# First version of the fused cross-attention and gated sparse-FFN megakernel: five hand-synchronised engine streams, with pairs of batches software-pipelined across first, loop and last plans

A Trainium2 kernel in raw Bass, reviewed for correctness before it was run.

## The reference

~~~python
import numpy as np
import jax
import jax.numpy as jnp
def _softmax(x, axis=-1):
    return jax.nn.softmax(x, axis=axis)
def _gelu(x):
    return jax.nn.gelu(x, approximate=True)
def _silu(x):
    return jax.nn.silu(x)
def _sigmoid(x):
    return jax.nn.sigmoid(x)
def _layernorm(x, axis=-1, eps=1e-05):
    m = jnp.mean(x, axis=axis, keepdims=True)
    v = jnp.var(x, axis=axis, keepdims=True)
    return (x - m) / jnp.sqrt(v + eps)
def _scatter_add(tgt, idx, src, axis=0):
    return tgt.at[idx].add(src)
def _segment_sum(src, seg, n):
    return jax.ops.segment_sum(src, seg, n)
kernel_name = 'mk_flamingo_gated_d1_seqx_r8_aa1519'
def setup_inputs(seed: int=0):
    np.random.seed(seed)
    _w = jnp.asarray
    def _rec_inputs():
        import jax
        import jax.numpy as jnp
        _rk = jax.random.key(seed)
        x = 7.22e-05 + 1 * jax.random.normal(jax.random.fold_in(_rk, 1), (32, 64, 512), jnp.float32)
        _lenS = 64 - jax.random.randint(jax.random.fold_in(_rk, 7), (32,), 0, max(1, 64 // 4) + 1, jnp.int32)
        _lenS2 = 64 - jax.random.randint(jax.random.fold_in(_rk, 8), (32,), 0, max(1, 64 // 4) + 1, jnp.int32)
        _ctx_4096P = jax.random.normal(jax.random.fold_in(_rk, 11), (32, 16, 512), jnp.float32)
        _ctx_4096c = jax.random.dirichlet(jax.random.fold_in(_rk, 511), 0.3 * jnp.ones((16,), jnp.float32), (32, 64))
        _ctx_4096t = jnp.einsum('bsk,bkd->bsd', _ctx_4096c, _ctx_4096P)
        _ctx_4096t = _ctx_4096t * jax.lax.rsqrt(jnp.mean(jnp.square(_ctx_4096t)) + 1e-12) * 0.953939
        ctx_4096 = 4.13588e-05 + 0.999923 * (_ctx_4096t + 0.3 * jax.random.normal(jax.random.fold_in(_rk, 611), (32, 64, 512), jnp.float32))
        _g = jax.random.normal(jax.random.fold_in(_rk, 9001), (2, 1), jnp.float32)
        _g = jnp.sign(_g) * jnp.maximum(jnp.abs(_g), 1.0) + (_g == 0) * 1.0
        g_xattn = _g[0]
        g_ffn = _g[1]
        return (x, ctx_4096, g_xattn, g_ffn)
    x, ctx_4096, g_xattn, g_ffn = _rec_inputs()
    def _L0_xattn_setup():
        import jax, jax.numpy as jnp
        import numpy as np
        B, C, N = (4, 64, 512)
        CH = C // 2
        key = jax.random.key(seed)
        ks = jax.random.split(key, 10)
        s = 1.0 / np.sqrt(C)
        return {'Q': jax.random.normal(ks[0], (B, C, N), dtype=jnp.float32), 'K': jax.random.normal(ks[1], (B, C, N), dtype=jnp.float32), 'V': jax.random.normal(ks[2], (B, C, N), dtype=jnp.float32), 'Wq': jax.random.normal(ks[3], (CH, C), dtype=jnp.float32) * s, 'bq': jax.random.normal(ks[4], (CH,), dtype=jnp.float32) * s, 'Wk': jax.random.normal(ks[5], (CH, C), dtype=jnp.float32) * s, 'bk': jax.random.normal(ks[6], (CH,), dtype=jnp.float32) * s, 'Wv': jax.random.normal(ks[7], (C, C), dtype=jnp.float32) * s, 'bv': jax.random.normal(ks[8], (C,), dtype=jnp.float32) * s, 'gamma': jnp.full((1,), 0.5, dtype=jnp.float32)}
    _L0_xattn_all = _L0_xattn_setup()
    _L0_xattn_in = {k: v for k, v in _L0_xattn_all.items() if k in ('Wq', 'bq', 'Wk', 'bk', 'Wv', 'bv', 'gamma')}
    del _L0_xattn_all
    def _L0_ffn_setup():
        import jax, jax.numpy as jnp
        import numpy as np
        DIM = 512
        INTER = 1792
        SPARSITY = 32
        RANK = 16
        key = jax.random.key(seed)
        ks = jax.random.split(key, 5)
        B, T = (32, 1)
        x = jax.random.normal(ks[0], (B, T, DIM), dtype=jnp.float32)
        c1_w = jax.random.normal(ks[1], (RANK, DIM), dtype=jnp.float32) * (1.0 / np.sqrt(DIM))
        c2_w = jax.random.normal(ks[2], (INTER, RANK), dtype=jnp.float32) * (1.0 / np.sqrt(RANK))
        w1 = jax.random.normal(ks[3], (INTER, DIM), dtype=jnp.float32) * (1.0 / np.sqrt(DIM))
        w2t = jax.random.normal(ks[4], (INTER, DIM), dtype=jnp.float32) * (1.0 / np.sqrt(INTER))
        return {'x': x, 'c1_w': c1_w, 'c2_w': c2_w, 'w1': w1, 'w2t': w2t}
    _L0_ffn_all = _L0_ffn_setup()
    _L0_ffn_in = {k: v for k, v in _L0_ffn_all.items() if k in ('c1_w', 'c2_w', 'w1', 'w2t')}
    del _L0_ffn_all
    return {'x': x, 'ctx_4096': ctx_4096, 'g_xattn': g_xattn, 'g_ffn': g_ffn, 'L0_xattn_Wq': _L0_xattn_in['Wq'], 'L0_xattn_bq': _L0_xattn_in['bq'], 'L0_xattn_Wk': _L0_xattn_in['Wk'], 'L0_xattn_bk': _L0_xattn_in['bk'], 'L0_xattn_Wv': _L0_xattn_in['Wv'], 'L0_xattn_bv': _L0_xattn_in['bv'], 'L0_xattn_gamma': _L0_xattn_in['gamma'], 'L0_ffn_c1_w': _L0_ffn_in['c1_w'], 'L0_ffn_c2_w': _L0_ffn_in['c2_w'], 'L0_ffn_w1': _L0_ffn_in['w1'], 'L0_ffn_w2t': _L0_ffn_in['w2t']}
def reference(x, ctx_4096, g_xattn, g_ffn, L0_xattn_Wq, L0_xattn_bq, L0_xattn_Wk, L0_xattn_bk, L0_xattn_Wv, L0_xattn_bv, L0_xattn_gamma, L0_ffn_c1_w, L0_ffn_c2_w, L0_ffn_w1, L0_ffn_w2t):
    import jax
    import jax.numpy as jnp
    def _L0_xattn_ref(Q, K, V, Wq, bq, Wk, bk, Wv, bv, gamma):
        import jax, jax.numpy as jnp
        import numpy as np
        B, C, N = (4, 64, 512)
        CH = C // 2
        q = jnp.einsum('oc,bcn->bon', Wq, Q) + bq[None, :, None]
        k = jnp.einsum('oc,bcn->bon', Wk, K) + bk[None, :, None]
        v = jnp.einsum('oc,bcn->bon', Wv, V) + bv[None, :, None]
        energy = jnp.einsum('bcn,bcm->bnm', q, k)
        attention = jax.nn.softmax(energy, axis=-1)
        out = jnp.einsum('bcm,bnm->bcn', v, attention)
        return gamma * out + V
    def _L0_ffn_ref(x, c1_w, c2_w, w1, w2t):
        import jax, jax.numpy as jnp
        import numpy as np
        DIM = 512
        INTER = 1792
        SPARSITY = 32
        RANK = 16
        B, T, M = x.shape
        xf = x.reshape(B * T, M)
        inter = xf @ c1_w.T @ c2_w.T
        n_blocks = INTER // SPARSITY
        blk = inter.reshape(B * T, n_blocks, SPARSITY)
        idx = jnp.argmax(blk, axis=-1) + jnp.arange(0, INTER, SPARSITY)
        w1_g = w1[idx]
        w2_g = w2t[idx]
        h = jax.nn.relu(jnp.einsum('bkm,bm->bk', w1_g, xf))
        out = jnp.einsum('bk,bkm->bm', h, w2_g)
        return out.reshape(B, T, M)
    x = x + jnp.tanh(g_xattn[0]) * _L0_xattn_ref(_layernorm(x, axis=-1), ctx_4096, ctx_4096, L0_xattn_Wq, L0_xattn_bq, L0_xattn_Wk, L0_xattn_bk, L0_xattn_Wv, L0_xattn_bv, L0_xattn_gamma)
    x = x + jnp.tanh(g_ffn[0]) * _L0_ffn_ref(_layernorm(x, axis=-1), L0_ffn_c1_w, L0_ffn_c2_w, L0_ffn_w1, L0_ffn_w2t)
    return x
_drawn_inputs = setup_inputs
def setup_inputs(seed=0):
    import zlib
    import numpy as np
    out = dict(_drawn_inputs(seed))
    spreads = {}
    factors = {}
    for name, (base, spread) in spreads.items():
        noise = np.random.default_rng([zlib.crc32(name.encode()), seed]).standard_normal(out[name].shape)
        drawn = base * np.exp(spread * noise) if base else spread * noise
        out[name] = jnp.asarray(drawn.astype(out[name].dtype))
    for name, factor in factors.items():
        out[name] = (out[name] * factor).astype(out[name].dtype)
    return out
~~~

## The kernel

A first version; none has passed the check yet.

The kernel runs the whole block for 16 pairs of batches: layer norm, cross-attention with hi/lo-split float32r operands, the tanh-gated residual, a second layer norm, the rank-16 block argmax and the selected FFN. Each engine walks the same step lists, `plan_first`, a three-trip `plan_loop` and `plan_last`, so the attention of one four-pair tile overlaps the FFN of the tile before it. The next pair's normalisation (`prep`) is issued one pair ahead, and its residual and mask one pair behind. Counting semaphores order every buffer, and weights are scaled by powers of two and split into fp16 halves during the first plan.

~~~python
from contextlib import ExitStack
import concourse.bass as bass
from concourse import mybir
F32 = mybir.dt.float32
F32R = mybir.dt.float32r
F16 = mybir.dt.float16
BF16 = mybir.dt.bfloat16
F8 = mybir.dt.float8e4
I32 = mybir.dt.int32
ALU = mybir.AluOpType
ACT = mybir.ActivationFunctionType
AX_X = mybir.AxisListType.X
RMAX = bass.bass_isa.ReduceOp.max
P = 128
B, C, N = 32, 64, 512
CH = C // 2
INTER, BLK, RANK = 1792, 32, 16
PAIRS = B // 2
TP = 4
TILES = PAIRS // TP
TOK = TP * P
NU = INTER // P
NC = N // P
MC = 4
MW = INTER // MC
EPS = 1e-5
SH_ROW = 96
BIG = 16384.0
W1_EXP = 3
W2_EXP = 10
RING = 3
USES = 24
def pair_items():
    return [("proj", 0, 0), ("proj", 0, 1), ("residual", -1, 0), ("ctx_t", 0, 0), ("energy", 0, 0), ("x2_t", -1, 0),
            ("energy", 0, 1), ("rank", -1, 0), ("shift", 0, 0), ("mask", -1, 0), ("handoff", 0, 0),
            ("probs", 0, 0), ("shift", 0, 1), ("weigh", 0, 0), ("prep", 1, 0), ("probs", 0, 1), ("weigh", 0, 1),
            ("attn_out", 0, 0)]
def spread(items, fillers):
    out, done = [], 0
    for n, item in enumerate(items):
        out.append(item)
        upto = len(fillers) * (n + 1) // len(items)
        out += fillers[done:upto]
        done = upto
    return out
def ffn_pieces():
    return [("units", u) for u in range(NU)] + [("down", j, h) for j in range(TP) for h in range(2)]
def weight_pieces():
    return [("w1", u) for u in range(NU)] + [("w2_max", u) for u in range(NU)] + [("w2_scale", 0)] + \
        [("w2", u) for u in range(NU)]
def plan_first():
    items = [("setup", 0, 0), ("prep", 0, 0)]
    for j in range(TP):
        for name, d, b in pair_items():
            if name == "handoff" or (j == 0 and d < 0):
                continue
            items.append((name, j + d, b))
    return spread(items, weight_pieces())
def plan_loop():
    items = []
    for j in range(TP):
        for name, d, b in pair_items():
            if name == "handoff" and j > 0:
                continue
            items.append((name, TP + j + d, b))
    at = items.index(("handoff", TP, 0)) + 1
    return items[:at] + spread(items[at:], ffn_pieces())
def plan_last():
    items = [(name, TP + d, b) for name, d, b in pair_items() if d < 0]
    return items + [("handoff", TP, 0)] + ffn_pieces()
def build(nc, x, ctx, w1, w2, wq, wk, wv, bq, bk, bv, c1, c2, scal, ident, tie, out):
    with ExitStack() as es:
        def sb(name, shape, dt):
            return es.enter_context(nc.sbuf_tensor(name, shape, dt))
        def sem(name):
            return es.enter_context(nc.semaphore(name))
        w1h, w1l = sb("w1h", [P, NC, INTER], F16), sb("w1l", [P, NC, INTER], F16)
        w2h, w2l = sb("w2h", [P, NU, N], F16), sb("w2l", [P, NU, N], F16)
        c1h, c1l = sb("c1h", [P, NC, P], F16), sb("c1l", [P, NC, P], F16)
        c2s = sb("c2s", [P, INTER], F32R)
        wqh, wql = sb("wqh", [P, P], F32R), sb("wql", [P, P], F32R)
        wkh, wkl = sb("wkh", [P, P], F32R), sb("wkl", [P, P], F32R)
        wvh, wvl = sb("wvh", [P, 2, P], F32R), sb("wvl", [P, 2, P], F32R)
        bqc, bkc, bvc = sb("bqc", [P, 1], F32), sb("bkc", [P, 1], F32), sb("bvc", [P, 1], F32)
        sc = sb("sc", [P, 3], F32)
        tanhs = sb("tanhs", [P, 2], F32)
        gbv = sb("gbv", [P, 1], F32)
        ffn_scale = sb("ffn_scale", [P, 1], F32)
        idf = sb("idf", [P, P], F32)
        idb = sb("idb", [P, P], BF16)
        tieb = sb("tieb", [P, P], BF16)
        neg_row, one_row = sb("neg_row", [1, P], BF16), sb("one_row", [1, TOK], BF16)
        half = sb("half", [P, 1], F32)
        rmax, rexp = sb("rmax", [P, NU + 1], F32), sb("rexp", [P, NU + 1], I32)
        rscale, rinv = sb("rscale", [P, NU + 1], I32), sb("rinv", [P, NU + 1], I32)
        w2max, w2q = sb("w2max", [P, NU], F32), sb("w2q", [P, NU], F32)
        gmax = sb("gmax", [P, 2], F32)
        gexp = sb("gexp", [P, 3], I32)
        w2scale = sb("w2scale", [P, NU], F32)
        xt, ct = sb("xt", [P, 2, N], F32), sb("ct", [P, 2, N], F32)
        xn = sb("xn", [P, N], F32)
        xh, xl = sb("xh", [P, N], F32R), sb("xl", [P, N], F32R)
        ch, cl = sb("ch", [P, N], F32R), sb("cl", [P, N], F32R)
        stat, mv, rstd = sb("stat", [P, 2, 6], F32), sb("mv", [P, 2, 2], F32), sb("rstd", [P, 2, 2], F32)
        qs, ks = sb("qs", [P, 2, N], F32R), sb("ks", [P, 2, N], F32R)
        vt = sb("vt", [P, 2, NC, P], F32R)
        nmax, ssum = sb("nmax", [P, 2, NC], F32), sb("ssum", [P, 2, NC], F32)
        lns, shf = sb("lns", [P, 2, NC], F32), sb("shf", [P, 2, NC], F32)
        shm = sb("shm", [P, NC, P], F32)
        ph, pl = sb("ph", [P, NC, N], F32R), sb("pl", [P, NC, N], F32R)
        pf = sb("pf", [P, 2, N], F32)
        uh, ul = sb("uh", [P, 2, N], F32R), sb("ul", [P, 2, N], F32R)
        att = sb("att", [P, N], F32)
        y = sb("y", [P, N], F32)
        ts = sb("ts", [P, P], F32R)
        bmax = sb("bmax", [P, 2, MW // BLK], F32)
        x2hn, x2ln = sb("x2hn", [P, NC, TOK], F16), sb("x2ln", [P, NC, TOK], F16)
        x2hc, x2lc = sb("x2hc", [P, NC, TOK], F16), sb("x2lc", [P, NC, TOK], F16)
        eqn, eqc = sb("eqn", [P, TP, INTER], F8), sb("eqc", [P, TP, INTER], F8)
        resn, resc = sb("resn", [P, TP, N], F32), sb("resc", [P, TP, N], F32)
        eqt = sb("eqt", [P, 2, TOK], BF16)
        hh, hl = sb("hh", [P, NU, TOK], F16), sb("hl", [P, NU, TOK], F16)
        ring = [es.enter_context(nc.psum_tensor(f"ring{i}", [P, N], F32)) for i in range(RING)]
        psU = es.enter_context(nc.psum_tensor("psU", [P, N], F32))
        psF = [es.enter_context(nc.psum_tensor(f"psF{i}", [P, N], F32)) for i in range(2)]
        psE = es.enter_context(nc.psum_tensor("psE", [P, N], F32))
        psM = es.enter_context(nc.psum_tensor("psM", [P, N], F32))
        s_small, s_x, s_w, s_out = sem("s_small"), [sem("s_x0"), sem("s_x1")], [sem(f"s_w{i}") for i in range(4)], sem("s_out")
        s_const, s_cast, s_tanh, s_c1pre, s_c1ps, s_c1hi, s_setup = (
            sem(n) for n in ("const", "cast", "tanh", "c1pre", "c1ps", "c1hi", "setup"))
        s_rs, s_wsc, s_wps, s_whi, s_wlo, s_free, s_gc, s_gall, s_w2hi, s_w2lo = (
            sem(n) for n in ("rs", "wsc", "wps", "whi", "wlo", "wfree", "gchain", "gall", "w2hi", "w2lo"))
        s_bn, s_pow, s_xn, s_hic, s_loc = (sem(n) for n in ("bn", "pow", "xn", "hic", "loc"))
        s_qkps, s_qkhi, s_qk = sem("qkps"), sem("qkhi"), sem("qk")
        s_ctps, s_cthi, s_vt = sem("ctps"), sem("cthi"), sem("vt")
        s_eps, s_emax, s_eexp = sem("eps"), sem("emax"), sem("eexp")
        s_ln, s_shc, s_shps, s_shin = sem("ln"), sem("shc"), sem("shps"), sem("shin")
        s_tps, s_thi, s_texp, s_pl, s_pv = sem("tps"), sem("thi"), sem("texp"), sem("pl"), sem("pv")
        s_uhi, s_u, s_ops, s_att, s_res = sem("uhi"), sem("u"), sem("ops"), sem("att"), sem("res")
        s_x2ps, s_x2hi, s_x2, s_rps, s_rhi, s_rank = (sem(n) for n in ("x2ps", "x2hi", "x2", "rps", "rhi", "rank"))
        s_mps, s_bmax, s_eq, s_hand = sem("mps"), sem("bmax"), sem("eq"), sem("hand")
        s_eqps, s_eqt, s_hps, s_hhi, s_h, s_dps, s_done = (
            sem(n) for n in ("eqps", "eqt", "hps", "hhi", "h", "dps", "done"))
        s_x2pow, s_rsum, s_rsn, s_x2n = sem("x2pow"), sem("rsum"), sem("rsn"), sem("x2n")
        hraw = hh.ap().rearrange("p u k -> p (u k)")[:, 0:2 * (5 * P + N)].bitcast(F32)
        NSMALL, NCAST = 11, 12
        block = es.enter_context(nc.Block())
        def wait(eng, s, value):
            if not isinstance(value, int) or value > 0:
                eng.wait_ge(s, value)
        def constant_wait(eng):
            eng.wait_ge(s_small, 16 * NSMALL)
        def walk(eng, steps):
            def go(plan, p0, t):
                for name, k, *rest in plan:
                    if name not in steps:
                        continue
                    if name in ("units", "down"):
                        steps[name](t, k, *rest)
                    elif name in ("w1", "w2_max", "w2_scale", "w2", "setup"):
                        steps[name](k)
                    elif name == "handoff":
                        steps[name](t)
                    else:
                        steps[name](p0 + k, k % TP, *rest)
            go(plan_first(), 0, 0)
            with eng.Fori(0, TILES - 1) as t:
                go(plan_loop(), TP * t, t)
            go(plan_last(), TP * (TILES - 1), TILES - 1)
        FREE = [(s_qk, 4, 1), (s_qk, 4, 2), (s_qk, 4, 3), (s_qk, 4, 4), (s_vt, 1, 1)]
        FREE += [(s_eexp, 8, n + 1) for n in range(8)] + [(s_shin, 2, 1)]
        FREE += [(s_texp, 8, n + 1) for n in range(4)] + [(s_shin, 2, 2)]
        FREE += [(s_texp, 8, n + 1) for n in range(4, 8)] + [(s_att, 1, 1)]
        Q0, CT0, E0, S0, T0, S1, T1, O0 = 0, 4, 5, 13, 14, 18, 19, 23
        @block.sync
        def _(eng):
            def load_pair(p, slot):
                eng.dma_start(xt[:, slot, :], x[p]).then_inc(s_x[slot], 16)
                eng.dma_start(ct[:, slot, :], ctx[p]).then_inc(s_x[slot], 16)
            wloads = [(w1, u) for u in range(NU)] + [(w2, u) for u in range(NU)] * 2
            def load_weights(n):
                if n < len(wloads):
                    src, u = wloads[n]
                    if n < 4:
                        eng.wait_ge(s_setup, 1)
                    else:
                        eng.wait_ge(s_free, n - 3)
                    eng.dma_start(resc[:, n % 4, :], src[u]).then_inc(s_w[n % 4], 16)
            def setup(_):
                load_pair(0, 0)
                eng.dma_start(hraw[:, 0:P], wq).then_inc(s_small, 16)
                eng.dma_start(hraw[:, P:2 * P], wk).then_inc(s_small, 16)
                eng.dma_start(hraw[:, 2 * P:4 * P], wv).then_inc(s_small, 16)
                eng.dma_start(hraw[:, 4 * P:5 * P], tie).then_inc(s_small, 16)
                eng.dma_start(idf[:, :], ident).then_inc(s_small, 16)
                eng.dma_start(bqc[:, :], bq).then_inc(s_small, 16)
                eng.dma_start(bkc[:, :], bk).then_inc(s_small, 16)
                eng.dma_start(bvc[:, :], bv).then_inc(s_small, 16)
                eng.dma_start(sc[:, :], scal).then_inc(s_small, 16)
                eng.dma_start(hraw[:, 5 * P:5 * P + N], c1).then_inc(s_small, 16)
                eng.dma_start(resc.ap().rearrange("p a b -> p (a b)")[:, 0:INTER], c2).then_inc(s_small, 16)
                load_pair(1, 1)
                for n in range(3):
                    load_weights(n)
            def residual(p, j, b):
                eng.wait_ge(s_rsn, p + 1)
                load_pair(p + 2, j % 2)
            def w_piece(kind):
                base = {"w1": 0, "w2_max": NU, "w2": 2 * NU}[kind]
                return lambda u: load_weights(base + u + 3)
            def down(t, j, h):
                if h == 1:
                    eng.wait_ge(s_done, TP * t + j + 1)
                    eng.dma_start(out[TP * t + j], resc[:, j, :]).then_inc(s_out, 16)
            steps = {"setup": setup, "residual": residual, "w1": w_piece("w1"), "w2_max": w_piece("w2_max"),
                     "w2": w_piece("w2"), "down": down}
            def go(plan, p0, t, last_pair):
                for name, k, *rest in plan:
                    if name == "residual":
                        if last_pair is None or k + 2 <= last_pair:
                            residual(p0 + k, k % TP, 0)
                    elif name == "down":
                        down(t, k, *rest)
                    elif name in steps:
                        steps[name](k)
            go(plan_first(), 0, 0, None)
            with eng.Fori(0, TILES - 2) as t:
                go(plan_loop(), TP * t, t, None)
            go(plan_loop(), TP * (TILES - 2), TILES - 2, 2 * TP - 1)
            go([s for s in plan_last() if s[0] != "residual"], TP * (TILES - 1), TILES - 1, None)
            eng.wait_ge(s_out, 16 * PAIRS)
        @block.gpsimd
        def _(eng):
            eng.memset(half[:, :], -0.5).then_inc(s_const, 1)
            eng.memset(neg_row[:, :], -BIG).then_inc(s_const, 1)
            eng.memset(one_row[:, :], 1.0).then_inc(s_const, 1)
            eng.memset(shm[:, :, :], 0.0).then_inc(s_const, 1)
            eng.wait_ge(s_const, 4)
            def prep(p, j, b):
                eng.wait_ge(s_bn, 3 * (p + 1))
                wait(eng, s_xn, 2 * p)
                eng.tensor_tensor(rstd[:, 0, 1:2], rstd[:, 0, 0:1], half[:, :], ALU.pow).then_inc(s_pow, 1)
                eng.wait_ge(s_hic, p + 1)
                wait(eng, s_qkps, 4 * p)
                eng.tensor_tensor(cl[:, :], ct[:, j % 2, :], ch[:, :].bitcast(F32), ALU.subtract).then_inc(s_loc, 1)
                eng.wait_ge(s_xn, 2 * p + 2)
                eng.tensor_tensor(xl[:, :], xn[:, :], xh[:, :].bitcast(F32), ALU.subtract).then_inc(s_loc, 1)
            def x2_t(p, j, b):
                eng.wait_ge(s_res, 3 * (p + 1))
                eng.tensor_tensor(rstd[:, 1, 1:2], rstd[:, 1, 0:1], half[:, :], ALU.pow).then_inc(s_x2pow, 1)
            def w2_scale(_):
                eng.wait_ge(s_gc, 2)
                eng.partition_all_reduce(gmax[:, 1:2], gmax[:, 0:1], P, RMAX).then_inc(s_gall, 1)
            def w2_low(u):
                n = 2 * NU + u
                eng.wait_ge(s_w2hi, 2 * (u + 1))
                eng.tensor_tensor(w2l[:, u, :], resc[:, n % 4, :], w2h[:, u, :], ALU.subtract).then_inc(s_free, 1)
            walk(eng, {"prep": prep, "x2_t": x2_t, "w2_scale": w2_scale, "w2": w2_low})
        @block.scalar
        def _(eng):
            act = eng.activation
            def setup(_):
                eng.wait_ge(s_small, 16 * NSMALL)
                act(tanhs[:, :], sc[:, 0:2], ACT.Tanh).then_inc(s_tanh, 1)
                eng.wait_ge(s_c1ps, 1)
                act(c1h[:, :, :], psE[:, :].rearrange("p (c r) -> p c r", c=NC), ACT.Copy).then_inc(s_c1hi, 1)
                eng.wait_ge(s_cast, NCAST)
            def proj(p, j, b):
                for i, (dst, bias) in enumerate(((qs, bqc), (ks, bkc))):
                    n = 2 * b + i
                    eng.wait_ge(s_qkps, 4 * p + n + 1)
                    wait(eng, s_tps, 8 * p - 4 + 4 * b)
                    act(dst[:, b, :], ring[(Q0 + n) % RING][:, :], ACT.Identity, bias=bias[:, 0:1]).then_inc(s_qkhi, 1)
            def ctx_t(p, j, b):
                eng.wait_ge(s_ctps, p + 1)
                wait(eng, s_pv, 8 * p)
                act(vt[:, :, :, 0:C], ring[CT0 % RING][:, :].rearrange("p (t b c) -> p b t c", t=NC, b=2),
                    ACT.Copy).then_inc(s_cthi, 1)
            def energy(p, j, b):
                for i in range(NC):
                    n = 4 * b + i
                    eng.wait_ge(s_emax, 8 * p + n + 1)
                    if i == 0:
                        wait(eng, s_ln, 2 * p - 1 + b)
                    bank = ring[(E0 + n) % RING]
                    act(bank[:, :], bank[:, :], ACT.Exp, bias=nmax[:, b, i:i + 1],
                        accum_out=ssum[:, b, i:i + 1]).then_inc(s_eexp, 1)
            def shift(p, j, b):
                eng.wait_ge(s_eexp, 8 * p + 4 * b + 4)
                wait(eng, s_shc, 6 * p - 3 + 3 * b)
                act(lns[:, b, :], ssum[:, b, :], ACT.Ln).then_inc(s_ln, 1)
                eng.wait_ge(s_shps, 2 * p + b + 1)
                bank = ring[(S0, S1)[b] % RING]
                act(qs[SH_ROW:P, b, :], bank[SH_ROW:P, :], ACT.Copy).then_inc(s_shin, 1)
            def probs(p, j, b):
                for i in range(NC):
                    n = 4 * b + i
                    bank = ring[((T0, T1)[b] + i) % RING]
                    eng.wait_ge(s_tps, 8 * p + n + 1)
                    wait(eng, s_pv, 8 * p + n - 3)
                    act(ph[:, i, :], bank[:, :], ACT.Exp).then_inc(s_thi, 1)
                    wait(eng, s_pl, 8 * p + n - 1)
                    act(pf[:, n % 2, :], bank[:, :], ACT.Exp).then_inc(s_texp, 1)
            def weigh(p, j, b):
                eng.wait_ge(s_pv, 8 * p + 4 * b + 4)
                wait(eng, s_ops, p)
                act(uh[:, b, :], psU[:, :], ACT.Copy).then_inc(s_uhi, 1)
            def attn_out(p, j, b):
                eng.wait_ge(s_ops, p + 1)
                wait(eng, s_rsn, p)
                act(att[:, :], ring[O0 % RING][:, :], ACT.Identity, bias=gbv[:, 0:1], scale=sc[:, 2:3]).then_inc(s_att, 1)
            def x2_t(p, j, b):
                eng.wait_ge(s_x2ps, p + 1)
                if not isinstance(p, int) or p >= TP:
                    eng.wait_ge(s_hand, 4 * (p // TP) if isinstance(p, int) else hand_of(p, j))
                act(x2hn[:, :, j * P:(j + 1) * P], psM[:, :].rearrange("p (c k) -> p c k", c=NC), ACT.Copy).then_inc(s_x2hi, 1)
            def hand_of(p, j):
                return p - j
            def w1_high(u):
                eng.wait_ge(s_wps, u + 1)
                act(w1h[:, :, u * P:(u + 1) * P], psF[u % 2][:, :].rearrange("p (c k) -> p c k", c=NC),
                    ACT.Copy).then_inc(s_whi, 1)
            def units(t, u):
                n = NU * t + u
                eng.wait_ge(s_eqps, n + 1)
                wait(eng, s_hps, NU * t + max(u - 1, 0))
                act(eqt[:, u % 2, :], psE[:, :], ACT.Copy).then_inc(s_eqt, 1)
                eng.wait_ge(s_hps, n + 1)
                if u == 0:
                    wait(eng, s_dps, TP * t)
                act(hh[:, u, :], psF[u % 2][:, :], ACT.Relu).then_inc(s_hhi, 1)
            walk(eng, {"setup": setup, "proj": proj, "ctx_t": ctx_t, "energy": energy, "shift": shift, "probs": probs,
                       "weigh": weigh, "attn_out": attn_out, "x2_t": x2_t, "w1": w1_high, "units": units})
        @block.vector
        def _(eng):
            def low(dst, full, high):
                return eng.tensor_tensor(dst, full, high, ALU.subtract)
            def scale_of(col, src, chain):
                eng.tensor_reduce(rmax[:, col:col + 1], src, AX_X, ALU.max, apply_absolute_value=True).then_inc(s_rs, 1)
                eng.wait_ge(s_rs, chain + 1)
                eng.tensor_scalar(rmax[:, col:col + 1], rmax[:, col:col + 1], 1e-30, None, ALU.max).then_inc(s_rs, 1)
                eng.wait_ge(s_rs, chain + 2)
                eng.tensor_scalar(rexp[:, col:col + 1], rmax[:, col:col + 1].bitcast(I32), 0x7F800000, None,
                                  ALU.bitwise_and).then_inc(s_rs, 1)
                eng.wait_ge(s_rs, chain + 3)
                eng.tensor_scalar(rscale[:, col:col + 1], rexp[:, col:col + 1], -1.0, float((254 + W1_EXP) << 23),
                                  ALU.mult, ALU.add).then_inc(s_rs, 1)
                eng.tensor_scalar(rinv[:, col:col + 1], rexp[:, col:col + 1], float(-(W1_EXP << 23)), None,
                                  ALU.add).then_inc(s_rs, 1)
                eng.wait_ge(s_rs, chain + 5)
            def setup(_):
                eng.wait_ge(s_small, 16 * NSMALL)
                cast = [(wqh[:, :], hraw[:, 0:P]), (wkh[:, :], hraw[:, P:2 * P]),
                        (wvh.ap().rearrange("p b k -> p (b k)"), hraw[:, 2 * P:4 * P]),
                        (tieb[:, :], hraw[:, 4 * P:5 * P]), (idb[:, :], idf[:, :]),
                        (c2s[:, :], resc.ap().rearrange("p a b -> p (a b)")[:, 0:INTER])]
                for dst, src in cast:
                    eng.tensor_copy(dst, src).then_inc(s_cast, 1)
                eng.wait_ge(s_cast, len(cast))
                low(wql[:, :], hraw[:, 0:P], wqh[:, :].bitcast(F32)).then_inc(s_cast, 1)
                low(wkl[:, :], hraw[:, P:2 * P], wkh[:, :].bitcast(F32)).then_inc(s_cast, 1)
                low(wvl.ap().rearrange("p b k -> p (b k)"), hraw[:, 2 * P:4 * P],
                    wvh.ap().rearrange("p b k -> p (b k)").bitcast(F32)).then_inc(s_cast, 1)
                eng.tensor_tensor(gbv[:, :], bvc[:, :], sc[:, 2:3], ALU.mult).then_inc(s_cast, 1)
                for r in (32, 96):
                    rows = slice(r, r + 32)
                    ins = low(c2s[rows, :], resc.ap().rearrange("p a b -> p (a b)")[rows, 0:INTER],
                              c2s[rows, :].bitcast(F32))
                    ins.then_inc(s_cast if r == 32 else s_setup, 1)
                raw = hraw[:, 5 * P:5 * P + N]
                scale_of(NU, raw, 0)
                eng.tensor_scalar(raw, raw, rscale[:, NU:NU + 1].bitcast(F32), None, ALU.mult).then_inc(s_c1pre, 1)
                eng.wait_ge(s_c1hi, 1)
                low(c1l[:, :, :], psE[:, :].rearrange("p (c r) -> p c r", c=NC), c1h[:, :, :]).then_inc(s_cast, 1)
            def prep(p, j, b):
                k = j % 2
                eng.wait_ge(s_x[k], 32 * (p // 2 + 1) if isinstance(p, int) else 16 * (p - k) + 32)
                eng.bn_stats(stat[:, 0, :], xt[:, k, :]).then_inc(s_bn, 1)
                wait(eng, s_qkps, 4 * p)
                wait(eng, s_loc, 2 * p)
                eng.tensor_copy(ch[:, :], ct[:, k, :]).then_inc(s_hic, 1)
                wait(eng, s_xn, 2 * p)
                constant_wait(eng)
                eng.wait_ge(s_bn, 3 * p + 1)
                eng.bn_aggr(mv[:, 0, :], stat[:, 0, :]).then_inc(s_bn, 1)
                eng.wait_ge(s_bn, 3 * p + 2)
                wait(eng, s_pow, p)
                eng.tensor_scalar(rstd[:, 0, 0:1], mv[:, 0, 1:2], EPS, None, ALU.add).then_inc(s_bn, 1)
                eng.wait_ge(s_pow, p + 1)
                eng.tensor_scalar(xn[:, :], xt[:, k, :], mv[:, 0, 0:1], rstd[:, 0, 1:2], ALU.subtract, ALU.mult).then_inc(s_xn, 1)
                eng.tensor_scalar(xh[:, :], xt[:, k, :], mv[:, 0, 0:1], rstd[:, 0, 1:2], ALU.subtract, ALU.mult).then_inc(s_xn, 1)
            def proj(p, j, b):
                for i, (dst, bias, row) in enumerate(((qs, bqc, 64), (ks, bkc, 32))):
                    n = 2 * b + i
                    rows = slice(row, row + 32)
                    eng.wait_ge(s_qkhi, 4 * p + n + 1)
                    eng.scalar_tensor_tensor(out=dst[rows, b, :], in0=ring[(Q0 + n) % RING][rows, :], scalar=bias[rows, 0:1],
                                             in1=dst[rows, b, :].bitcast(F32), op0=ALU.add, op1=ALU.subtract).then_inc(s_qk, 1)
            def ctx_t(p, j, b):
                eng.wait_ge(s_cthi, p + 1)
                wait(eng, s_pv, 8 * p)
                low(vt[:, :, :, C:P], ring[CT0 % RING][:, :].rearrange("p (t b c) -> p b t c", t=NC, b=2),
                    vt[:, :, :, 0:C].bitcast(F32)).then_inc(s_vt, 1)
            def energy(p, j, b):
                if True:
                    wait(eng, s_shc, 6 * p - 3 + 3 * b)
                for i in range(NC):
                    n = 4 * b + i
                    eng.wait_ge(s_eps, 8 * p + n + 1)
                    eng.tensor_reduce(nmax[:, b, i:i + 1], ring[(E0 + n) % RING][:, :], AX_X, ALU.max,
                                      negate=True).then_inc(s_emax, 1)
            def shift(p, j, b):
                eng.wait_ge(s_ln, 2 * p + b + 1)
                eng.wait_ge(s_emax, 8 * p + 4 * b + 4)
                wait(eng, s_shps, 2 * p + b)
                c = 6 * p + 3 * b
                eng.tensor_tensor(shm[:, :, SH_ROW].bitcast(F32R), nmax[:, b, :], lns[:, b, :], ALU.subtract).then_inc(s_shc, 1)
                eng.tensor_tensor(shf[:, b, :], nmax[:, b, :], lns[:, b, :], ALU.subtract).then_inc(s_shc, 1)
                eng.wait_ge(s_shc, c + 2)
                low(shm[:, :, SH_ROW + 1], shf[:, b, :], shm[:, :, SH_ROW]).then_inc(s_shc, 1)
            def probs(p, j, b):
                for i in range(NC):
                    n = 4 * b + i
                    eng.wait_ge(s_texp, 8 * p + n + 1)
                    wait(eng, s_pv, 8 * p + n - 3)
                    low(pl[:, i, :], pf[:, n % 2, :], ph[:, i, :].bitcast(F32)).then_inc(s_pl, 1)
            def weigh(p, j, b):
                eng.wait_ge(s_uhi, 2 * p + b + 1)
                wait(eng, s_ops, p)
                low(ul[:, b, :], psU[:, :], uh[:, b, :].bitcast(F32)).then_inc(s_u, 1)
            def residual(p, j, b):
                k = j % 2
                eng.wait_ge(s_att, p + 1)
                if not isinstance(p, int) or p >= TP:
                    eng.wait_ge(s_hand, p - j)
                wait(eng, s_x2n, 2 * p)
                eng.tensor_tensor(att[:, :], att[:, :], ct[:, k, :], ALU.add).then_inc(s_rsum, 1)
                eng.wait_ge(s_rsum, p + 1)
                eng.scalar_tensor_tensor(out=resn[:, j, :], in0=att[:, :], scalar=tanhs[:, 0:1], in1=xt[:, k, :],
                                         op0=ALU.mult, op1=ALU.add).then_inc(s_rsn, 1)
                eng.wait_ge(s_rsn, p + 1)
                eng.bn_stats(stat[:, 1, :], resn[:, j, :]).then_inc(s_res, 1)
                constant_wait(eng)
                eng.wait_ge(s_res, 3 * p + 1)
                eng.bn_aggr(mv[:, 1, :], stat[:, 1, :]).then_inc(s_res, 1)
                eng.wait_ge(s_res, 3 * p + 2)
                wait(eng, s_x2pow, p)
                eng.tensor_scalar(rstd[:, 1, 0:1], mv[:, 1, 1:2], EPS, None, ALU.add).then_inc(s_res, 1)
            def norm(p, j):
                eng.wait_ge(s_x2pow, p + 1)
                wait(eng, s_x2ps, p)
                eng.tensor_scalar(y[:, :], resn[:, j, :], mv[:, 1, 0:1], rstd[:, 1, 1:2], ALU.subtract,
                                  ALU.mult).then_inc(s_x2n, 2)
            def x2_t(p, j, b):
                norm(p, j)
                eng.wait_ge(s_x2hi, p + 1)
                cols = slice(j * P, (j + 1) * P)
                low(x2ln[:, :, cols], psM[:, :].rearrange("p (c k) -> p c k", c=NC), x2hn[:, :, cols]).then_inc(s_x2, 1)
            def rank(p, j, b):
                eng.wait_ge(s_rps, p + 1)
                wait(eng, s_mps, MC * p)
                inv = rinv[:, NU:NU + 1].bitcast(F32)
                eng.tensor_scalar(ts[:, :], psM[:, 0:P], inv, None, ALU.mult).then_inc(s_rhi, 1)
                eng.wait_ge(s_rhi, p + 1)
                rows = slice(64, P)
                eng.scalar_tensor_tensor(out=ts[rows, :], in0=psM[rows, 0:P], scalar=inv[rows, :], in1=ts[rows, :].bitcast(F32),
                                         op0=ALU.mult, op1=ALU.subtract).then_inc(s_rank, 1)
            def mask(p, j, b):
                for c in range(MC):
                    v = psM[:, 0:MW].rearrange("p (n k) -> p n k", k=BLK)
                    n = MC * p + c
                    eng.wait_ge(s_mps, n + 1)
                    wait(eng, s_eq, n - 1)
                    bm = bmax[:, c % 2, :]
                    eng.tensor_reduce(bm, v, AX_X, ALU.max).then_inc(s_bmax, 1)
                    constant_wait(eng)
                    eng.wait_ge(s_bmax, n + 1)
                    eng.tensor_tensor(eqn[:, j, c * MW:(c + 1) * MW].rearrange("p (n k) -> p n k", k=BLK), v,
                                      bm.unsqueeze(2).broadcast_to([P, MW // BLK, BLK]), ALU.is_equal,
                                      saturate=False).then_inc(s_eq, 1)
            def handoff(t):
                eng.wait_ge(s_x2, TP * (t + 1))
                eng.wait_ge(s_eq, MC * TP * (t + 1))
                eng.wait_ge(s_x2hi, TP * (t + 1))
                wait(eng, s_hps, NU * t)
                if isinstance(t, int) and t == 0:
                    pass
                eng.tensor_copy(x2hc[:, :, :], x2hn[:, :, :]).then_inc(s_hand, 1)
                eng.tensor_copy(x2lc[:, :, :], x2ln[:, :, :]).then_inc(s_hand, 1)
                eng.tensor_copy(eqc[:, :, :].bitcast(I32), eqn[:, :, :].bitcast(I32)).then_inc(s_hand, 1)
                eng.wait_ge(s_free, 3 * NU)
                wait(eng, s_out, 16 * TP * t)
                eng.tensor_copy(resc[:, :, :], resn[:, :, :]).then_inc(s_hand, 1)
            def w1_piece(u):
                n = u
                eng.wait_ge(s_w[n % 4], 16 * (n // 4 + 1))
                scale_of(u, resc[:, n % 4, :], 5 * (u + 1))
                eng.tensor_scalar(resc[:, n % 4, :], resc[:, n % 4, :], rscale[:, u:u + 1].bitcast(F32), None,
                                  ALU.mult).then_inc(s_wsc, 1)
                eng.wait_ge(s_whi, u + 1)
                cols = slice(u * P, (u + 1) * P)
                low(w1l[:, :, cols], psF[u % 2][:, :].rearrange("p (c k) -> p c k", c=NC), w1h[:, :, cols]).then_inc(s_free, 1)
            def w2_max(u):
                n = NU + u
                eng.wait_ge(s_w[n % 4], 16 * (n // 4 + 1))
                eng.tensor_reduce(w2max[:, u:u + 1], resc[:, n % 4, :], AX_X, ALU.max,
                                  apply_absolute_value=True).then_inc(s_free, 1)
            def w2_scale(_):
                eng.wait_ge(s_free, 2 * NU)
                eng.tensor_tensor(w2q[:, :], w2max[:, :], rinv[:, 0:NU].bitcast(F32), ALU.mult).then_inc(s_gc, 1)
                eng.wait_ge(s_gc, 1)
                eng.tensor_reduce(gmax[:, 0:1], w2q[:, :], AX_X, ALU.max).then_inc(s_gc, 1)
                eng.wait_ge(s_gall, 1)
                eng.tensor_scalar(gmax[:, 0:1], gmax[:, 1:2], 1e-30, None, ALU.max).then_inc(s_gc, 1)
                eng.wait_ge(s_gc, 3)
                eng.tensor_scalar(gexp[:, 0:1], gmax[:, 0:1].bitcast(I32), 0x7F800000, None, ALU.bitwise_and).then_inc(s_gc, 1)
                eng.wait_ge(s_gc, 4)
                eng.tensor_scalar(gexp[:, 1:2], gexp[:, 0:1], -1.0, float((254 + W2_EXP) << 23), ALU.mult, ALU.add).then_inc(s_gc, 1)
                eng.tensor_scalar(gexp[:, 2:3], gexp[:, 0:1], float(-(W2_EXP << 23)), None, ALU.add).then_inc(s_gc, 1)
                eng.wait_ge(s_gc, 6)
                eng.tensor_scalar(w2scale[:, :], rinv[:, 0:NU].bitcast(F32), gexp[:, 1:2].bitcast(F32), None, ALU.mult).then_inc(s_gc, 1)
                eng.wait_ge(s_tanh, 1)
                eng.tensor_scalar(ffn_scale[:, :], tanhs[:, 1:2], gexp[:, 2:3].bitcast(F32), None, ALU.mult).then_inc(s_gc, 1)
                eng.wait_ge(s_gc, 8)
            def w2_piece(u):
                n = 2 * NU + u
                s = w2scale[:, u:u + 1]
                eng.wait_ge(s_w[n % 4], 16 * (n // 4 + 1))
                eng.tensor_scalar(w2h[:, u, :], resc[:, n % 4, :], s, None, ALU.mult).then_inc(s_w2hi, 1)
                eng.tensor_scalar(resc[:, n % 4, :], resc[:, n % 4, :], s, None, ALU.mult).then_inc(s_w2hi, 1)
            def units(t, u):
                n = NU * t + u
                eng.wait_ge(s_hhi, n + 1)
                eng.scalar_tensor_tensor(out=hl[:, u, :], in0=psF[u % 2][:, :], scalar=0.0, in1=hh[:, u, :],
                                         op0=ALU.max, op1=ALU.subtract).then_inc(s_h, 1)
            def down(t, j, h):
                if h == 1:
                    eng.wait_ge(s_dps, TP * t + j + 1)
                    eng.wait_ge(s_hand, 4 * t + 4)
                    eng.scalar_tensor_tensor(out=resc[:, j, :], in0=psF[j % 2][:, :], scalar=ffn_scale[:, 0:1],
                                             in1=resc[:, j, :], op0=ALU.mult, op1=ALU.add).then_inc(s_done, 1)
            walk(eng, {"setup": setup, "prep": prep, "proj": proj, "ctx_t": ctx_t, "energy": energy, "shift": shift,
                       "probs": probs, "weigh": weigh, "residual": residual, "x2_t": x2_t, "rank": rank, "mask": mask,
                       "handoff": handoff, "w1": w1_piece, "w2_max": w2_max, "w2_scale": w2_scale, "w2": w2_piece,
                       "units": units, "down": down})
        @block.tensor
        def _(eng):
            mm = eng.matmul
            def bank_free(p, use):
                k = use - RING
                s, per, n = FREE[k % USES]
                wait(eng, s, per * p + n - (per if k < 0 else 0))
            def setup(_):
                eng.wait_ge(s_c1pre, 1)
                for c in range(NC):
                    last = eng.transpose(psE[:, c * P:(c + 1) * P], hraw[:, 5 * P + c * P:5 * P + (c + 1) * P], idf[:, :])
                last.then_inc(s_c1ps, 1)
                eng.wait_ge(s_cast, NCAST)
                eng.wait_ge(s_setup, 1)
                eng.wait_ge(s_const, 4)
            def proj(p, j, b):
                rows = slice(b * C, (b + 1) * C)
                if b == 0:
                    eng.wait_ge(s_hic, p + 1)
                    eng.wait_ge(s_xn, 2 * p + 2)
                    eng.wait_ge(s_loc, 2 * p + 2)
                for i, (wh, wl, vh, vl) in enumerate(((wqh, wql, xh, xl), (wkh, wkl, ch, cl))):
                    n = 2 * b + i
                    bank_free(p, Q0 + n)
                    o = ring[(Q0 + n) % RING][:, :]
                    mm(o, wh[rows, :], vh[rows, :], start=True, stop=False)
                    mm(o, wl[rows, :], vh[rows, :], start=False, stop=False)
                    mm(o, wh[rows, :], vl[rows, :], start=False, stop=True).then_inc(s_qkps, 1)
            def ctx_t(p, j, b):
                bank_free(p, CT0)
                for c in range(NC):
                    cols = slice(c * P, (c + 1) * P)
                    last = eng.transpose(ring[CT0 % RING][:, cols], ct[:, j % 2, cols], idf[:, :])
                last.then_inc(s_ctps, 1)
            def energy(p, j, b):
                eng.wait_ge(s_qk, 4 * p + 2 * b + 2)
                for i in range(NC):
                    bank_free(p, E0 + 4 * b + i)
                    mm(ring[(E0 + 4 * b + i) % RING][:, :], qs[:, b, i * P:(i + 1) * P], ks[:, b, :],
                       start=True, stop=True).then_inc(s_eps, 1)
            def shift(p, j, b):
                use = (S0, S1)[b]
                eng.wait_ge(s_shc, 6 * p + 3 * b + 3)
                bank_free(p, use)
                for c in range(NC):
                    last = eng.transpose(ring[use % RING][:, c * P:(c + 1) * P], shm[:, c, :], idf[:, :])
                last.then_inc(s_shps, 1)
            def probs(p, j, b):
                eng.wait_ge(s_shin, 2 * p + b + 1)
                for i in range(NC):
                    use = (T0, T1)[b] + i
                    bank_free(p, use)
                    mm(ring[use % RING][:, :], ks[:, b, i * P:(i + 1) * P], qs[:, b, :], start=True, stop=True).then_inc(s_tps, 1)
            def weigh(p, j, b):
                eng.wait_ge(s_vt, p + 1)
                wait(eng, s_u, 2 * p + b)
                for i in range(NC):
                    eng.wait_ge(s_thi, 8 * p + 4 * b + i + 1)
                    mm(psU[:, :], vt[:, b, i, :], ph[:, i, :], start=(i == 0), stop=False)
                    eng.wait_ge(s_pl, 8 * p + 4 * b + i + 1)
                    mm(psU[:, :], vt[:, b, i, :], pl[:, i, :], start=False, stop=(i == NC - 1)).then_inc(s_pv, 1)
            def attn_out(p, j, b):
                bank_free(p, O0)
                o = ring[O0 % RING][:, :]
                for b in range(2):
                    eng.wait_ge(s_u, 2 * p + b + 1)
                    mm(o, wvh[:, b, :], uh[:, b, :], start=(b == 0), stop=False)
                    mm(o, wvl[:, b, :], uh[:, b, :], start=False, stop=False)
                    last = mm(o, wvh[:, b, :], ul[:, b, :], start=False, stop=(b == 1))
                last.then_inc(s_ops, 1)
            def x2_t(p, j, b):
                eng.wait_ge(s_x2n, 2 * p + 2)
                wait(eng, s_eq, MC * p)
                for c in range(NC):
                    cols = slice(c * P, (c + 1) * P)
                    last = eng.transpose(psM[:, cols], y[:, cols], idf[:, :])
                last.then_inc(s_x2ps, 1)
            def rank(p, j, b):
                eng.wait_ge(s_x2, p + 1)
                cols = slice(j * P, (j + 1) * P)
                for c in range(NC):
                    mm(psM[:, 0:P], c1h[:, c, :], x2hn[:, c, cols], start=(c == 0), stop=False)
                    mm(psM[:, 0:P], c1l[:, c, :], x2hn[:, c, cols], start=False, stop=False)
                    last = mm(psM[:, 0:P], c1h[:, c, :], x2ln[:, c, cols], start=False, stop=(c == NC - 1))
                last.then_inc(s_rps, 1)
            def mask(p, j, b):
                eng.wait_ge(s_rank, p + 1)
                for c in range(MC):
                    if c > 0:
                        eng.wait_ge(s_eq, MC * p + c)
                    mm(psM[:, 0:MW], ts[:, :], c2s[:, c * MW:(c + 1) * MW], start=True, stop=True).then_inc(s_mps, 1)
            def w1_piece(u):
                eng.wait_ge(s_wsc, u + 1)
                wait(eng, s_free, u - 1)
                for c in range(NC):
                    last = eng.transpose(psF[u % 2][:, c * P:(c + 1) * P], resc[:, u % 4, c * P:(c + 1) * P], idf[:, :])
                last.then_inc(s_wps, 1)
            def turn_mask(t, u):
                if u == 0:
                    eng.wait_ge(s_hand, 4 * t + 3)
                constant_wait(eng)
                wait(eng, s_eqt, NU * t + u)
                for j in range(TP):
                    last = mm(psE[:, j * P:(j + 1) * P], eqc[:, j, u * P:(u + 1) * P], idb[:, :], start=True, stop=True)
                last.then_inc(s_eqps, 1)
            def units(t, u):
                n = NU * t + u
                if u == 0:
                    turn_mask(t, 0)
                if u < 2:
                    wait(eng, s_done, TP * t)
                wait(eng, s_h, NU * t + max(u - 1, 0))
                eng.wait_ge(s_eqt, n + 1)
                o = psF[u % 2][:, :]
                cols = slice(u * P, (u + 1) * P)
                mm(o, tieb[:, :], eqt[:, u % 2, :], start=True, stop=False)
                mm(o, neg_row[:, :], one_row[:, :], start=False, stop=False)
                for c in range(NC):
                    mm(o, w1h[:, c, cols], x2hc[:, c, :], start=False, stop=False)
                    mm(o, w1l[:, c, cols], x2hc[:, c, :], start=False, stop=False)
                    last = mm(o, w1h[:, c, cols], x2lc[:, c, :], start=False, stop=(c == NC - 1))
                last.then_inc(s_hps, 1)
                if u + 1 < NU:
                    turn_mask(t, u + 1)
            def down(t, j, h):
                o = psF[j % 2][:, :]
                if h == 0:
                    eng.wait_ge(s_h, NU * (t + 1))
                    if j >= 2:
                        eng.wait_ge(s_done, TP * t + j - 1)
                cols = slice(j * P, (j + 1) * P)
                for u in range(h * NU // 2, (h + 1) * NU // 2):
                    mm(o, hh[:, u, cols], w2h[:, u, :], start=(u == 0), stop=False)
                    mm(o, hl[:, u, cols], w2h[:, u, :], start=False, stop=False)
                    last = mm(o, hh[:, u, cols], w2l[:, u, :], start=False, stop=(u == NU - 1))
                if h == 1:
                    last.then_inc(s_dps, 1)
            walk(eng, {"setup": setup, "proj": proj, "ctx_t": ctx_t, "energy": energy, "shift": shift, "probs": probs,
                       "weigh": weigh, "attn_out": attn_out, "x2_t": x2_t, "rank": rank, "mask": mask, "w1": w1_piece,
                       "units": units, "down": down})
_DT = {"float32": F32}
def kernel(**inputs):
    import numpy as np
    import concourse.bacc as bacc
    from concourse.bass_utils import run_bass_kernel_spmd as run
    g = {k: np.asarray(v) for k, v in inputs.items()}
    f = np.float32
    zc = np.zeros((C, P - 3 * CH), f)
    wqt, wkt, wvt = g["L0_xattn_Wq"].T, g["L0_xattn_Wk"].T, g["L0_xattn_Wv"].T
    zv = np.zeros((C, C), f)
    z1 = np.zeros((BLK - RANK, N), f)
    z2 = np.zeros((BLK - RANK, INTER), f)
    c1, c2t = g["L0_ffn_c1_w"], g["L0_ffn_c2_w"].T
    zb = np.zeros((P - 3 * CH,), f)
    ones2 = np.concatenate([np.ones((2,), f), np.zeros((P - 3 * CH - 2,), f)])
    u = np.arange(P)
    before = (u[:, None] < u[None, :]) & (u[:, None] // BLK == u[None, :] // BLK)
    tie = (BIG * (np.eye(P) - before)).astype(f)
    arrays = {
        "x": g["x"].reshape(PAIRS, P, N),
        "ctx": g["ctx_4096"].reshape(PAIRS, P, N),
        "w1": g["L0_ffn_w1"].reshape(NU, P, N),
        "w2": g["L0_ffn_w2t"].reshape(NU, P, N),
        "wq": np.concatenate([np.concatenate([wqt, wqt, wqt, zc], 1)] * 2, 0),
        "wk": np.concatenate([np.concatenate([wkt, wkt, wkt, zc], 1)] * 2, 0),
        "wv": np.concatenate([np.concatenate([wvt, zv, zv, wvt], 1)] * 2, 0),
        "bq": np.concatenate([g["L0_xattn_bq"]] * 3 + [zb])[:, None],
        "bk": np.concatenate([g["L0_xattn_bk"]] * 3 + [ones2])[:, None],
        "bv": np.concatenate([g["L0_xattn_bv"]] * 2)[:, None],
        "c1": np.concatenate([c1, z1] * 4, 0),
        "c2": np.concatenate([c2t, z2] * 4, 0),
        "scal": np.tile(np.concatenate([g["g_xattn"], g["g_ffn"], g["L0_xattn_gamma"]])[None, :], (P, 1)),
        "ident": np.eye(P, dtype=f),
        "tie": tie,
    }
    arrays = {k: np.ascontiguousarray(v) for k, v in arrays.items()}
    nc = bacc.Bacc("TRN2", target_bir_lowering=False, num_devices=1, dynamic_dma_scratch_size=8192)
    args = [nc.dram_tensor(f"in_{k}", v.shape, mybir.dt.from_np(v.dtype), kind="ExternalInput").ap()
            for k, v in arrays.items()]
    args.append(nc.dram_tensor("out_0", (PAIRS, P, N), F32, kind="ExternalOutput").ap())
    build(nc, *args)
    r = run(nc, [{f"in_{k}": v for k, v in arrays.items()}], core_ids=[0])
    return r.results[0]["out_0"].reshape(B, C, N)
~~~

## The check

The check is the build for the chip, then a run in the instruction-level simulator with its race detector on. The run must end, and the outputs must be finite and agree with the reference within bounds. The ways it can end:

A. it passes
B. a data race: two accesses to the same memory (SBUF, PSUM or DRAM) that nothing orders, a PSUM bank conflict among them
C. a semaphore race: a wait that different increments can meet, or an increment or clear that is not ordered with a wait and can change what the wait sees
D. deadlock or hang: instructions wait on each other for ever, whether the build finds the cycle, the simulator stops, or the run times out
E. NaN or inf turns up in an output or on the way
F. wrong values: finite, but they differ from the reference by more than the check allows
G. a read of memory that was never written or still holds another tile's data, or an access out of bounds
H. the build refuses the kernel: no space, an operand or instruction that the hardware rules do not allow, or a check of the builder such as low-precision accumulation
I. the chip stops the program with an error

## The review, before the run

**Space.** The large SBUF tensors sum to about 217,000 bytes per partition, plus about 1 KB of small ones. With an 8 KiB DMA scratch, about 221,000 are available. PSUM is 3+1+2+1+1 = 8 banks. It fits.

**PSUM ring.** There are 24 uses per pair and 24 % 3 = 0, so each use keeps its bank from pair to pair. `FREE` has 24 entries, each naming the last reader of its use (`s_qk`, `s_vt`, `s_eexp`, `s_shin`, `s_texp`, `s_att`). PE issues them in numeric order. Safe.

**Other banks.**
- `psM`: `x2_t` waits `s_eq` at `MC * p`, `rank` waits `s_x2`, and `mask` waits `s_rank` and then `s_eq`.
- `psF`: guarded by `s_h` and `s_done`.
- `psE`: guarded by `s_eqt`.
- `psU`: guarded by `s_u`.
- Where ACT and DVE read the same bank, DVE first waits for ACT's semaphore.

**Buffers.**
- `ph`/`pl` wait `s_pv` at 8p+n-3, and `pf` waits `s_pl` at 8p+n-1; both are exact.
- `qs` waits `s_tps` at 8p-4+4b.
- `resn`, `x2hn` and `eqn` are held until `s_hand` reaches four per tile.
- `resc` staging waits `s_free` at n-3, and its 42 increments are ordered from DVE to GpSimd.
- `s_cast` totals 12 and `s_small` totals 11 DMAs.

**Numerics.**
- The rows [qh, qh, ql, shift] against [kh, kl, kh, 1] give a split product plus the softmax shift.
- Exponent arithmetic on int32 uses values with few significant bits, so it is exact.
- The int32 copy of fp8 masks normally sees at most one 0x38 byte per word. That survives an fp32 round trip if one occurs.
- ±16384 cancels before the w1 terms are added.

**Pair loads against `prep`.** This place deserves the least trust.

`pair_items` holds `("prep", 1, 0)`, and `plan_loop` appends `(name, TP + j + d, b)`. Only `handoff` is filtered. `walk` runs `eng.Fori(0, TILES - 1)`, so t = 0, 1, 2 with `p0 = TP * t`. In the last trip p0 = 8, and at j = 3 the prep index is k = 4+3+1 = 8. The call is therefore `prep(16, 0, 0)`, but only pairs 0 to 15 exist.

DVE begins that step with `eng.wait_ge(s_x[k], ... 16 * (p - k) + 32)`. With k = 0 the value is 16·16+32 = 288, which is nine loads of slot 0 at 32 each.

Sync peels its last trip: `go(plan_loop(), TP * (TILES - 2), TILES - 2, 2 * TP - 1)`, with `k + 2 <= last_pair`.
- Residual indices there are k = 3, 4, 5, 6.
- The first three load pairs 13, 14 and 15. The fourth would load pair 16 and is skipped.
- `plan_last` drops sync's residual altogether.

Slot 0 therefore receives pairs 0, 2, ..., 14. That is eight loads, so `s_x[0]` stops at 8·32 = 256.

No later instruction raises it, so the 288 wait cannot be met. DVE stops before `probs` b = 1 of pair 15. GpSimd waits in the same step for `s_bn` ≥ 51. ACT and PE then stall on `s_pl` and `s_ring`-release semaphores such as `s_texp`, and sync on `s_done`. The peeled sync loop avoids an out-of-range DRAM read, but the other engines' walk has no matching guard.

The same formula is right at the earlier edges. `prep(4)` needs 96 and pairs 0, 2, 4 give 96. `prep(8)` needs 160 and five loads give 160. The fault is confined to the final trip.

**Could something fail sooner?** The remaining build risks are the fp8-by-bf16 matmul in `turn_mask`, `ALU.pow` on GpSimd and `partition_all_reduce`. No unordered pair of accesses was found in the first plan or the earlier trips. Same-engine reads after writes carry explicit waits.

Chances: A 3%, B 4%, C 2%, D 82%, E 1%, F 2%, G 1%, H 4%, I 1%.

Forecast: D

## The result

The version deadlocked.

~~~text
DeadlockException: Deadlock detected!
simulate(): machine quiescent with 21 timeline(s) still parked — deadlock:
  core 0 I-1512: parked on SemWait { wait: SyncWait { sync_type: semaphore, id: 146, ant_name: Some("pl"), wait_mode: sem_ge_reg, wait_value: None, wait_reg: Some("Activation_tmp_1434") }, receive_overhead_ns: 8 }
  core 0 I-1514: parked on DeviceAcquire { device: Engine { engine: Activation, component: WAIT_STAGE }, role: OTHER, parts: DeviceParts { mask: 65535, mode: 0 } }
  core 0 I-253: parked on SemWait { wait: SyncWait { sync_type: semaphore, id: 169, ant_name: Some("done"), wait_mode: sem_ge_imm, wait_value: Some(12), wait_reg: None }, receive_overhead_ns: 0 }
  core 0 I-3261: parked on SemWait { wait: SyncWait { sync_type: semaphore, id: 101, ant_name: Some("s_x0"), wait_mode: sem_ge_reg, wait_value: None, wait_reg: Some("DVE_tmp_3258") }, receive_overhead_ns: 7 }
  core 0 I-3263: parked on DeviceAcquire { device: Engine { engine: DVE, component: WAIT_STAGE }, role: OTHER, parts: DeviceParts { mask: 65535, mode: 0 } }
  core 0 I-427: parked on SemWait { wait: SyncWait { sync_type: semaphore, id: 125, ant_name: Some("bn"), wait_mode: sem_ge_reg, wait_value: None, wait_reg: Some("Pool_tmp_423") }, receive_overhead_ns: 8 }
  core 0 I-5296: parked on DeviceAcquire { device: Engine { engine: PE, component: WAIT_STAGE }, role: OTHER, parts: DeviceParts { mask: 65535, mode: 0 } }
  core 0 I-5296: parked on SemWait { wait: SyncWait { sync_type: semaphore, id: 146, ant_name: Some("pl"), wait_mode: sem_ge_reg, wait_value: None, wait_reg: Some("PE_tmp_5112") }, receive_overhead_ns: 29 }
  core 0 I-5298: parked on DeviceAcquire { device: Engine { engine: PE, component: WAIT_STAGE }, role: OTHER, parts: DeviceParts { mask: 65535, mode: 0 } }
  core 0 I-5300: parked on DeviceAcquire { device: Engine { engine: PE, component: WAIT_STAGE }, role: OTHER, parts: DeviceParts { mask: 65535, mode: 0 } }
  core 0 I-5302: parked on DeviceAcquire { device: Engine { engine: PE, component: WAIT_STAGE }, role: OTHER, parts: DeviceParts { mask: 65535, mode: 0 } }
  core 0 I-5304: parked on DeviceAcquire { device: Engine { engine: PE, component: WAIT_STAGE }, role: OTHER, parts: DeviceParts { mask: 65535, mode: 0 } }
  core 0 I-5306: parked on DeviceAcquire { device: Engine { engine: PE, component: WAIT_STAGE }, role: OTHER, parts: DeviceParts { mask: 65535, mode: 0 } }
  core 0 I-5308: parked on DeviceAcquire { device: Engine { engine: PE, component: WAIT_STAGE }, role: OTHER, parts: DeviceParts { mask: 65535, mode: 0 } }
[cut]
~~~

## The repair

A later version passed the same check. Against the failing version:

~~~diff
--- before.py
+++ after.py
@@ -56,11 +56,11 @@
                 continue
             items.append((name, j + d, b))
     return spread(items, weight_pieces())
-def plan_loop():
+def plan_loop(final=False):
     items = []
     for j in range(TP):
         for name, d, b in pair_items():
-            if name == "handoff" and j > 0:
+            if name == "handoff" and j > 0 or name == "prep" and final and j == TP - 1:
                 continue
             items.append((name, TP + j + d, b))
     at = items.index(("handoff", TP, 0)) + 1
@@ -141,6 +141,7 @@
         s_mps, s_bmax, s_eq, s_hand = sem("mps"), sem("bmax"), sem("eq"), sem("hand")
         s_eqps, s_eqt, s_hps, s_hhi, s_h, s_dps, s_done = (
             sem(n) for n in ("eqps", "eqt", "hps", "hhi", "h", "dps", "done"))
+        s_passed = {nc.vector.engine: sem("passed_dve"), nc.tensor.engine: sem("passed_pe")}
         s_x2pow, s_rsum, s_rsn, s_x2n = sem("x2pow"), sem("rsum"), sem("rsn"), sem("x2n")
         hraw = hh.ap().rearrange("p u k -> p (u k)")[:, 0:2 * (5 * P + N)].bitcast(F32)
         NSMALL, NCAST = 11, 12
@@ -148,8 +149,8 @@
         def wait(eng, s, value):
             if not isinstance(value, int) or value > 0:
                 eng.wait_ge(s, value)
-        def constant_wait(eng):
-            eng.wait_ge(s_small, 16 * NSMALL)
+        def carry_wait(eng):
+            eng.sem_inc(s_passed[eng.engine], 1)
         def walk(eng, steps):
             def go(plan, p0, t):
                 for name, k, *rest in plan:
@@ -164,8 +165,9 @@
                     else:
                         steps[name](p0 + k, k % TP, *rest)
             go(plan_first(), 0, 0)
-            with eng.Fori(0, TILES - 1) as t:
+            with eng.Fori(0, TILES - 2) as t:
                 go(plan_loop(), TP * t, t)
+            go(plan_loop(final=True), TP * (TILES - 2), TILES - 2)
             go(plan_last(), TP * (TILES - 1), TILES - 1)
         FREE = [(s_qk, 4, 1), (s_qk, 4, 2), (s_qk, 4, 3), (s_qk, 4, 4), (s_vt, 1, 1)]
         FREE += [(s_eexp, 8, n + 1) for n in range(8)] + [(s_shin, 2, 1)]
@@ -380,8 +382,8 @@
                 wait(eng, s_loc, 2 * p)
                 eng.tensor_copy(ch[:, :], ct[:, k, :]).then_inc(s_hic, 1)
                 wait(eng, s_xn, 2 * p)
-                constant_wait(eng)
                 eng.wait_ge(s_bn, 3 * p + 1)
+                carry_wait(eng)
                 eng.bn_aggr(mv[:, 0, :], stat[:, 0, :]).then_inc(s_bn, 1)
                 eng.wait_ge(s_bn, 3 * p + 2)
                 wait(eng, s_pow, p)
@@ -440,8 +442,8 @@
                                          op0=ALU.mult, op1=ALU.add).then_inc(s_rsn, 1)
                 eng.wait_ge(s_rsn, p + 1)
                 eng.bn_stats(stat[:, 1, :], resn[:, j, :]).then_inc(s_res, 1)
-                constant_wait(eng)
                 eng.wait_ge(s_res, 3 * p + 1)
+                carry_wait(eng)
                 eng.bn_aggr(mv[:, 1, :], stat[:, 1, :]).then_inc(s_res, 1)
                 eng.wait_ge(s_res, 3 * p + 2)
                 wait(eng, s_x2pow, p)
@@ -473,8 +475,8 @@
                     wait(eng, s_eq, n - 1)
                     bm = bmax[:, c % 2, :]
                     eng.tensor_reduce(bm, v, AX_X, ALU.max).then_inc(s_bmax, 1)
-                    constant_wait(eng)
                     eng.wait_ge(s_bmax, n + 1)
+                    carry_wait(eng)
                     eng.tensor_tensor(eqn[:, j, c * MW:(c + 1) * MW].rearrange("p (n k) -> p n k", k=BLK), v,
                                       bm.unsqueeze(2).broadcast_to([P, MW // BLK, BLK]), ALU.is_equal,
                                       saturate=False).then_inc(s_eq, 1)
@@ -643,8 +645,8 @@
             def turn_mask(t, u):
                 if u == 0:
                     eng.wait_ge(s_hand, 4 * t + 3)
-                constant_wait(eng)
                 wait(eng, s_eqt, NU * t + u)
+                carry_wait(eng)
                 for j in range(TP):
                     last = mm(psE[:, j * P:(j + 1) * P], eqc[:, j, u * P:(u + 1) * P], idb[:, :], start=True, stop=True)
                 last.then_inc(s_eqps, 1)
~~~

## Which parts matter

Each of these was run through the same check:

- only the part of the repair at lines 59 to 59 (from `def plan_loop():`) of the failing version: deadlocked, as before

## Why

**The fault.** `TILES` is 4. In `walk`, `with eng.Fori(0, TILES - 1) as t:` gives trips t = 0, 1, 2. Every trip takes the same `plan_loop()`, which appends `(name, TP + j + d, b)` and filters only `handoff`. With `("prep", 1, 0)` and j = 3 the index is k = 8. In the last trip `p0` is 8, so DVE and GpSimd run `prep(16, 0, 0)`, although the pairs are 0 to 15.

DVE's first wait there evaluates `16 * (p - k) + 32` with p = 16, k = 0, which is 288 on `s_x[0]`. Only `load_pair` in the sync block raises that semaphore, by 32 per load. Sync peels its last trip with `last_pair` = 2 * TP - 1 = 7. Of residuals k = 3, 4, 5, 6 it skips the fourth, so pair 16 is never loaded. Slot 0 receives pairs 0, 2, ..., 14: eight loads, 256.

**Matching the message.** `plan_loop` has 58 items after `handoff` and 22 fillers. `prep` at j = 3 is item 54 of those, counting from 0. 22 * 54 // 58 = 20 fillers precede it: 14 `units` and the `down` steps of j = 0, 1, 2.
- **DVE**: it has therefore raised `s_done` to 11 in trip t = 2 when it parks on `s_x0`. Its `probs` for b = 1 of pair 15 and its `down` of j = 3 come later in its order.
- **Sync**: it is past its last `load_pair` and parks on `done` at 12, which is 4·2+3+1. DVE would raise it only after `prep(16)`. Nothing behind sync's wait loads a pair either, so this is a missing increment.
- **GpSimd**: in the same `prep(16)` it waits `s_bn` for 51, and DVE has given 48. The message prints `bn` for Pool.
- **ACT**: in `probs`, b = 1 of pair 15, n = 6 needs `s_pl` 125, and DVE stopped at 124.
- **PE**: it gets through that `probs` step, then needs `s_pl` 125 in `weigh`. The message prints `pl` for both ACT and PE.

**The repair.** Three places work together:
- the parameter in `def plan_loop(final=False):`;
- the added condition `name == "prep" and final and j == TP - 1`;
- the peeled trip in `walk`: `eng.Fori(0, TILES - 2)` followed by `go(plan_loop(final=True), TP * (TILES - 2), TILES - 2)`.

They remove the step that asks for a pair that does not exist. This is a cure: `plan_last` keeps only `d < 0` items, the handoff and the FFN pieces, so no `proj` would have read what `prep(16)` produced. Sync's own `plan_loop()` calls need no change, because its `steps` has no `prep`.

The run with line 59 alone deadlocked, as the code predicts: the parameter has no reader and no caller. The three places together, without the rest of the repair, were not run. By the counts above they remove the wait that stopped DVE.

**Unrelated to the deadlock.** `s_passed`, and `carry_wait` in place of `constant_wait`, do not touch it. `constant_wait` asks for 16·11 = 176 on `s_small`. The eleven setup loads supply that, and DVE and PE were far past setup. No printed line names `s_small`, and no code waits on `s_passed`.

**Not settled.** The failing run ended at the deadlock, so it cannot show whether the `carry_wait` lines answer some other complaint of the check. The parked list is cut, and its register waits print no values. The values 288, 51 and 125 come from the code.

## On a chip

It would hang on a chip too: no instruction raises `s_x[0]` above 256, so the wait for 288 can never be met, and the run would be expected to end in a timeout. This rests on the code's counts and on the Trainium skill's page "Debugging Trainium Hangs", which lists unsatisfiable semaphore waits as a cause of kernel hangs; no chip run is shown.

## The review in hindsight

The review was right in letter and cause. The deciding step was to put the last trip's numbers into the plan ("at j = 3 the prep index is k = 4+3+1 = 8"). It then counted the producer separately: `s_x[0]` "stops at 8·32 = 256" against a wait for 288. Comparing sync's peeled loop with the unpeeled `walk` of the other engines showed why the two sides disagree.

It also foresaw that DVE stops before `probs` b = 1 of pair 15, that GpSimd waits `s_bn` for 51, and that sync waits on `s_done`. All three are consistent with the message, which prints `s_x0`, `bn` and `done` but neither the 51 nor the pair.

One detail of the aftermath is wrong: "ACT and PE then stall on `s_pl` and `s_ring`-release semaphores such as `s_texp`". There is no semaphore called `s_ring`. PE's last bank wait in that `probs` step is `FREE[19]`, which is `s_texp` at 8·15+5 = 125. ACT reaches it, because its n = 4 and n = 5 need `s_pl` only at 123 and 124. PE therefore passes and parks on `s_pl` in `weigh`, and the printed PE and ACT semaphore waits name `pl`. The slip does not affect the forecast.

## What to carry to other kernels

When a step list runs one item ahead inside a loop, put the last trip's numbers into every look-ahead step and compare the index with the number of items that exist. When one engine's stream peels the last trip and skips work there, check that every consumer's stream drops the matching step: total the producer's increments over all plans and compare them with the largest value any consumer waits for. A parameter added to a shared plan, with a default that keeps the old behaviour, changes nothing until a filter reads it and a caller passes it; the run with the signature alone deadlocked as before.
